# A change to a kernel

A Trainium2 kernel in raw Bass. Each change is traced through the code before it is run; then its result is given, and at the end why.

## The inputs

From the reference program:

~~~python
kernel_name = 'mk_cond_seq_d1_seqx_r4_7206e9'
~~~

The reference program's inputs, by name, type and shape:

~~~text
x: float32 [16, 256, 256]
cond_1024: float32 [16, 256]
L0_cond_W_ada: float32 [256, 256]
L0_cond_b_ada: float32 [256]
L0_cond_ln1_g: float32 [256]
L0_cond_ln1_b: float32 [256]
L0_cond_Wqkv: float32 [3072, 256]
L0_cond_qn_g: float32 [64]
L0_cond_qn_b: float32 [64]
L0_cond_kn_g: float32 [64]
L0_cond_kn_b: float32 [64]
L0_cond_Wout: float32 [256, 1024]
L0_cond_mlp_g: float32 [256]
L0_cond_mlp_b: float32 [256]
L0_cond_Wgate: float32 [8, 256]
L0_cond_fc1s: float32 [8, 1024, 256]
L0_cond_b1s: float32 [8, 1024]
L0_cond_fc2s: float32 [8, 256, 1024]
L0_cond_b2s: float32 [8, 256]
~~~

## The kernel

This version passes the check below. Parts that the changes do not touch are left out, as marked.

~~~python
import numpy as np
import concourse.bass as bass
from concourse import mybir
from contextlib import ExitStack
F32 = mybir.dt.float32
F32R = mybir.dt.float32r
BF16 = mybir.dt.bfloat16
I32 = mybir.dt.int32
U32 = mybir.dt.uint32
ALU = mybir.AluOpType
ACT = mybir.ActivationFunctionType
AX = mybir.AxisListType
P = 128
B, N, D = 16, 256, 256
H, HD = 16, 64
E, DD = 8, 1024
TOK = B * N
CAP = TOK // E
EPS = 1e-5
TT = N // P
DC = D // P
HC = DD // P
UNITS = H // 2
GU = UNITS // 2
GW = GU * 2 * HD
TILES = TOK // P
KT = CAP // P
ROW = D + E
BIG = 4096.0
BITS = 30
STEPS = BITS // 2
UPPER_STEPS = 7
UNROLLED = 4
NEWTON = 3
FIRST_LOOPED, LAST_LOOPED = 2, B - 2
CHUNKS = {(7, 0): ("q", 0), (7, 1): ("k", 0), (0, 0): ("q", 1), (0, 1): ("k", 1), (1, 0): ("v", 0), (1, 1): ("v", 1),
          (3, 0): ("q", 0), (3, 1): ("k", 0), (4, 0): ("q", 1), (4, 1): ("k", 1), (5, 0): ("v", 0), (5, 1): ("v", 1)}
ODD_STEPS = (0, 1, 7)
def group_of(b, hp):
    return b * 2 + (3 if hp == 7 else 1 if hp in ODD_STEPS else 2)
def batch_slots(b):
    cur, nxt, prv = 0 <= b < B, b + 1 < B, 1 <= b <= B
    out = [(hp, pos, name, "act") for (hp, pos), (name, _) in CHUNKS.items() if (cur if hp < 2 else nxt)]
    if prv:
        out += [(0, 2, "wout", "dve"), (6, 0, "tokT", "act"), (6, 1, "gate", "dve")]
    if nxt:
        out += [(1, 2, "xT", "act")]
    return sorted(out)
# ... lines 49 to 51 left out
    def hit(kind, b, key):
        totals[kind] = totals.get(kind, 0) + 1
        table[kind, b, key] = totals[kind]
# ... lines 55 to 76 left out
COUNTS = make_counts()
def through(kind, b, key):
    if isinstance(b, int):
        return COUNTS[kind, b, key]
    first, second = COUNTS[kind, FIRST_LOOPED, key], COUNTS[kind, FIRST_LOOPED + 1, key]
    step = second - first
    assert COUNTS[kind, LAST_LOOPED, key] == first + step * (LAST_LOOPED - FIRST_LOOPED)
    return b * step + (first - step * FIRST_LOOPED)
def bank_free(b, key):
    bi = b if isinstance(b, int) else FIRST_LOOPED + 1
    if ("free", bi, key) not in COUNTS:
        return None
    who, count = COUNTS["free", bi, key]
    if isinstance(b, int):
        return who, count
    who1, c1 = COUNTS["free", bi + 1, key]
    who0, c0 = COUNTS["free", bi - 1, key]
    assert who0 == who1 == who and c1 - count == count - c0
    return who, b * (c1 - count) + (count - (c1 - count) * bi)
def slot_bank(b, key):
    return COUNTS["bank", b if isinstance(b, int) else FIRST_LOOPED, key]
class Need:
    def __init__(self, eng):
        self.eng = eng
    def __call__(self, sem, count):
        if isinstance(count, int) and count <= 0:
            return
        self.eng.wait_ge(sem, count)
def over_batches(eng, batch):
    batch(-1, cur=False, nxt=True, prv=False)
    batch(0, cur=True, nxt=True, prv=False)
    batch(1, cur=True, nxt=True, prv=True)
    with eng.Fori(FIRST_LOOPED, LAST_LOOPED + 1) as b:
        batch(b, cur=True, nxt=True, prv=True)
    batch(B - 1, cur=True, nxt=False, prv=True)
    batch(B, cur=False, nxt=False, prv=True)
def build(nc, x, condT, w_adaT, vecs, w_qkvT, w_outT, w_gateT, experts, b2s, consts, out):
    ctx = ExitStack()
    with ctx:
        place = [ctx]
        def sb(name, shape, dt=F32):
            return place[0].enter_context(nc.sbuf_tensor(name, shape, dt))
        def ps(name, shape):
            return ctx.enter_context(nc.psum_tensor(name, shape, F32))
        def sem(name):
            return ctx.enter_context(nc.semaphore(name))
        rows_dram = nc.dram_tensor("rows_dram", [TOK, ROW], F32, kind="Internal").ap()
        NV = vecs.shape[1]
        NCON = consts.shape[1]
        vec = sb("vec", [P, NV])
        con = sb("con", [P, NCON])
        LN1_G, LN1_B, B_ADA, MLP_G, MLP_B, GQ, BQ, GK, BK = 0, 2, 4, 6, 8, 10, 11, 12, 13
        ident = con[:, 0:P]
# ... lines 130 to 134 left out
        AT = 3 * P + 33
# ... lines 136 to 140 left out
        NH = 4 * GU * 2
# ... lines 142 to 176 left out
        V = [sb(f"V{i}", [P, TT, GW]) for i in range(2)]
# ... lines 178 to 193 left out
        NP = 2 * P
# ... lines 195 to 215 left out
        RA, RB = 32, 16
        AK = P // RB
# ... lines 218 to 228 left out
        got = [sb(f"got{i}", [P, KT, ROW]) for i in range(2)]
        gT = sb("gT", [P, DC, CAP])
        gT_hi = sb("gT_hi", [P, DC, CAP], F32R)
        gT_lo = sb("gT_lo", [P, DC, CAP], F32R)
# ... lines 233 to 237 left out
        tile_b = sb("tile_b", [P, TILES * E], BF16)
        one_a = sb("one_a", [P, RA, TILES * E], BF16)
        one_b = sb("one_b", [P, RB, TILES * E], BF16)
        val_b = sb("val_b", [P, 2, RB, TILES * E], BF16)
# ... lines 242 to 249 left out
        ch = [ps(f"ch{i}", [P, 512]) for i in range(2)]
        mx = ps("mx", [P, 1024])
        sc = ps("sc", [P, 1024])
# ... lines 253 to 298 left out
        dve_step = sem("dve_step")
        free_sem = {"act": act_read, "dve": dve_read}
        class Chain:
            def __init__(self, eng, semaphore, base=0):
                self.eng, self.sem, self.base, self.n = eng, semaphore, base, 0
            def count(self):
                return self.base + self.n
            def base_loop(self, base):
                self.kept, self.base = self.base, self.base + base
            def base_end(self, base):
                self.base = self.kept + base
            def __call__(self, ins):
                self.n += 1
                ins.then_inc(self.sem, 1)
                self.eng.wait_ge(self.sem, self.count())
        logits_ready = sem("logits_ready")
        exp_done = sem("exp_done")
        gates_ready = sem("gates_ready")
        gates_out = sem("gates_out")
        gates_transposed = sem("gates_transposed")
        counted_ready = sem("counted_ready")
        totals_ready = sem("totals_ready")
        n4_ready = sem("n4_ready")
        firsts_ready = sem("firsts_ready")
        rank_ready = sem("rank_ready")
        rank_transposed = sem("rank_transposed")
        hot_ready = sem("hot_ready")
        lists_ready = sem("lists_ready")
        index_a_ready = sem("index_a_ready")
        lists_spread = sem("lists_spread")
        index_ready = sem("index_ready")
        b2_in = sem("b2_in")
        fc_in = [sem(f"fc_in{i}") for i in range(2)]
        gathered = [sem(f"gathered{i}") for i in range(2)]
        scattered = sem("scattered")
        g_transposed = sem("g_transposed")
        gT_ready = sem("gT_ready")
        b1_in = sem("b1_in")
        gT_lo_ready = sem("gT_lo_ready")
        w1_hi_ready = sem("w1_hi_ready")
        first_w1_lo_ready = sem("first_w1_lo_ready")
        first_w2_lo_ready = sem("first_w2_lo_ready")
        w1_lo_ready = sem("w1_lo_ready")
        w2_hi_ready = sem("w2_hi_ready")
        w2_lo_ready = sem("w2_lo_ready")
        y_split = sem("y_split")
        y_hi_ready = sem("y_hi_ready")
        fc1_done = sem("fc1_done")
        gelu_done = sem("gelu_done")
        fc2_done = sem("fc2_done")
        fc2_read = sem("fc2_read")
        y_ready = sem("y_ready")
        block = ctx.enter_context(nc.Block())
        def raw_qk(g, c):
            return (prob[g][:, :] if c == 0 else qn[1][:, 2 * g:2 * g + 2, :].rearrange("p a n -> p (a n)")).rearrange("p (a n) -> p a n", a=2)
        def raw_v(c):
            return V[c][:, :, :].rearrange("p t n -> p (t n)")
        def split_qk(w, g, c):
            return w[:, c, 0:2 * H * HD].rearrange("p (a g n) -> p g a n", a=2, g=2)[:, g, :, :]
        def three_passes(psum, l_hi, l_lo, r_hi, r_lo, first, last):
            nc.tensor.matmul(psum, l_lo, r_hi, start=first, stop=False)
            nc.tensor.matmul(psum, l_hi, r_lo, start=False, stop=False)
            return nc.tensor.matmul(psum, l_hi, r_hi, start=False, stop=last)
        fc2_bank = (sc[:, 0:D], sc[:, 512:512 + D], av[:, 0:D], pq[:, 0:D])
        def over_experts(eng, expert):
            expert(0, 0, 0)
            expert(1, 0, 1)
            with eng.Fori(1, E // 2 - 1) as i:
                expert(i * 2, i, 0)
                expert(i * 2 + 1, i, 1)
            expert(E - 2, E // 2 - 1, 0)
            expert(E - 1, E // 2 - 1, 1)
        def w_lo_wait(eng, layer, e):
            if isinstance(e, int) and e == 0:
                eng.wait_ge((first_w1_lo_ready, first_w2_lo_ready)[layer - 1], 1)
            else:
                eng.wait_ge((w1_lo_ready, w2_lo_ready)[layer - 1], e)
        def is_last(e):
            return isinstance(e, int) and e == E - 1
        def next_pair(pair, par):
            return pair + 1 if par else pair
        def raw_w(par):
            return fcw[par][:, 0:W1], fcw[par][:, W1:W1 + W2]
        def flat(t):
            return t[:, :, :].rearrange("p a n -> p (a n)")
        def store_rows(sp, b):
            Need(sp)(xh2_ready, b)
            r = (rows_dram[bass.ds((b - 1) * N, N)] if not isinstance(b, int)
                 else rows_dram[(b - 1) * N:b * N])
            sp.dma_start(r[:, 0:D].rearrange("(t p) d -> p t d", p=P), xh2[:, :, :]).then_inc(row_out, 16)
        def phase23_sync(sp):
            need = Need(sp)
            sp.wait_ge(logits_ready, 1)
            sp.dma_start(b2_sb[:, :, :].rearrange("p e d -> p (e d)"),
                         b2s.rearrange("(o e) d -> o (e d)", o=1).to_broadcast([P, E * D])).then_inc(b2_in, 16)
            def load(e, par):
                src = experts[e] if isinstance(e, int) else experts[bass.ds(e, 1)].rearrange("o p n -> p (o n)")
                sp.dma_start(fcw[par][:, :], src[:, 0:W1 + W2]).then_inc(fc_in[par], 16)
# ... lines 397 to 401 left out
            store_rows(sp, B)
            def expert(e, par):
                w_lo_wait(sp, 2, e)
                load(e + 2, par)
            expert(0, 0)
            expert(1, 1)
            with sp.Fori(1, E // 2 - 1) as i:
                expert(i * 2, 0)
                expert(i * 2 + 1, 1)
        def phase23_pool(pool):
            w1, w2 = raw_w(0)
            pool.wait_ge(w1_hi_ready, 1)
            nc.gpsimd.tensor_tensor(flat(w1_lo), w1, flat(w1_hi).bitcast(F32), ALU.subtract).then_inc(first_w1_lo_ready, 1)
            pool.wait_ge(w2_hi_ready, 1)
            nc.gpsimd.tensor_tensor(flat(w2_lo[0]), w2, flat(w2_hi[0]).bitcast(F32), ALU.subtract).then_inc(first_w2_lo_ready, 1)
            pool.wait_ge(index_ready, 1)
            pool.wait_ge(gates_out, 16)
            pool.wait_ge(row_out, B * 16)
            pool.wait_ge(tok_out, B * 16)
            def gather(e):
                par = e % 2
                if e >= 2:
                    pool.wait_ge(y_ready, (e - 1) * KT)
                for k in range(KT):
                    nc.gpsimd.indirect_dma_start(
                        out=got[par][:, k, :], out_offset=None, in_=rows_dram,
                        in_offset=bass.IndirectOffsetOnAxis(ap=index[:, e * KT + k:e * KT + k + 1].bitcast(U32), axis=0),
                        compute_op=ALU.bypass).then_inc(gathered[par], 16)
            gather(0)
            gather(1)
            for e in range(E):
                if e >= 1:
                    pool.wait_ge(scattered, 16 * KT * e)
                for k in range(KT):
                    pool.wait_ge(y_ready, e * KT + k + 1)
                    nc.gpsimd.indirect_dma_start(
                        out=out.rearrange("b n d -> (b n) d"),
                        out_offset=bass.IndirectOffsetOnAxis(ap=index[:, e * KT + k:e * KT + k + 1].bitcast(U32), axis=0),
                        in_=yout[e % 2][:, k, :], in_offset=None,
                        compute_op=ALU.add).then_inc(scattered, 16)
                if e + 2 < E:
                    gather(e + 2)
            pool.wait_ge(scattered, 16 * KT * E)
        def phase23_scalar(act):
            act.wait_ge(logits_ready, 1)
            nc.scalar.activation(gates[:, :, :], gates[:, :, :], ACT.Exp).then_inc(exp_done, 1)
            def split_w1(pair, par):
                act.wait_ge(fc_in[par], (pair + 1) * 16)
                nc.scalar.activation(flat(w1_hi), raw_w(par)[0], ACT.Copy).then_inc(w1_hi_ready, 1)
            def split_w2(par):
                nc.scalar.activation(flat(w2_hi[par]), raw_w(par)[1], ACT.Copy).then_inc(w2_hi_ready, 1)
            def tokens(e):
                act.wait_ge(g_transposed, e + 1)
                if not (isinstance(e, int) and e == 0):
                    act.wait_ge(gT_lo_ready, e)
                for dst in (gT_hi, gT):
                    for c in range(DC):
                        ins = nc.scalar.activation(dst[:, c, :], mx[:, c * CAP:(c + 1) * CAP], ACT.Identity,
                                                   bias=vec[:, MLP_B + c:MLP_B + c + 1], scale=vec[:, MLP_G + c:MLP_G + c + 1])
                ins.then_inc(gT_ready, 1)
            split_w1(0, 0)
            split_w2(0)
            tokens(0)
            act.wait_ge(b1_in, 16)
            def expert(e, pair, par):
                for hc in range(HC):
                    act.wait_ge(fc1_done, e * HC + hc + 1)
                    if not (isinstance(e, int) and e == 0 and hc < 2):
                        act.wait_ge(y_split, e * HC + hc - 1)
                    b1 = (b1_sb[:, e, hc:hc + 1] if isinstance(e, int) else flat(b1_sb)[:, bass.ds(e * HC + hc, 1)])
                    nc.scalar.activation(yT[:, hc % 2, :], ch[hc % 2][:, :], ACT.Gelu_apprx_tanh, bias=b1).then_inc(gelu_done, 1)
                if not is_last(e):
                    split_w1(next_pair(pair, par), 1 - par)
                    tokens(e + 1)
                    split_w2(1 - par)
            over_experts(act, expert)
        def phase23_tensor(pe):
            pe.wait_ge(gates_ready, 1)
            for blk in range(2):
                ins = nc.tensor.transpose(mx[:, blk * P:(blk + 1) * P],
                                          gates[:, blk * 16:(blk + 1) * 16, :].rearrange("p t e -> p (t e)"), ident)
            ins.then_inc(gates_transposed, 1)
            def totals(step):
                pe.wait_ge(counted_ready, step)
                nc.tensor.matmul(av[:, 0:3], same_b[:, :], cnt[:, :], start=True, stop=True).then_inc(totals_ready, 1)
            for step in range(UPPER_STEPS):
                totals(step + 1)
            with pe.Fori(0, (STEPS - UPPER_STEPS) // UNROLLED) as i:
                for step in range(UNROLLED):
                    totals(i * UNROLLED + (UPPER_STEPS + step + 1))
            pe.wait_ge(n4_ready, 1)
            nc.tensor.matmul(av[:, 4:8], earlier_tile, n4[:, :], start=True, stop=False)
            nc.tensor.matmul(av[:, 4:8], same_expert, d4[:, :], start=False, stop=True).then_inc(firsts_ready, 1)
            pe.wait_ge(rank_ready, 1)
            for blk in range(2):
                ins = nc.tensor.transpose(mx[:, 512 + blk * P:512 + (blk + 1) * P], rank[:, blk, :], ident)
            ins.then_inc(rank_transposed, 1)
            pe.wait_ge(hot_ready, 1)
            for e in range(E):
                q = 32 * (e % 4)
                for t in range(TILES):
                    c = t * E + e
                    ins = nc.tensor.matmul(ch[e // 4][q:q + RA, 0:2 * RB], one_a[:, :, c], val_b[:, :, :, c].rearrange("p v b -> p (v b)"),
                                           start=(t == 0), stop=(t == TILES - 1))
            ins.then_inc(lists_ready, 1)
            pe.wait_ge(index_a_ready, 1)
            for h in range(2):
                ins = nc.tensor.matmul(pq[:, h * 4 * KT:(h + 1) * 4 * KT], spread_a[:, h, :, :].rearrange("p a b -> p (a b)"), same_tile,
                                       start=True, stop=True)
            ins.then_inc(lists_spread, 1)
            pe.wait_ge(gathered[0], 16 * KT)
            for c in range(DC):
                for k in range(KT):
                    ins = nc.tensor.transpose(mx[:, c * CAP + k * P:c * CAP + (k + 1) * P], got[0][:, k, c * P:(c + 1) * P], ident)
            ins.then_inc(g_transposed, 1)
            def expert(e, pair, par):
                pe.wait_ge(w1_hi_ready, e + 1)
                w_lo_wait(pe, 1, e)
                pe.wait_ge(gT_ready, e + 1)
                pe.wait_ge(gT_lo_ready, e + 1)
                for hc in range(HC):
                    if not (isinstance(e, int) and e == 0 and hc < 2):
                        pe.wait_ge(gelu_done, e * HC + hc - 1)
                    for c in range(DC):
                        cols = slice(hc * P, (hc + 1) * P)
                        ins = three_passes(ch[hc % 2][:, :], w1_hi[:, c, cols], w1_lo[:, c, cols], gT_hi[:, c, :], gT_lo[:, c, :],
                                           c == 0, c == DC - 1)
                    ins.then_inc(fc1_done, 1)
                if not is_last(e):
                    pe.wait_ge(gathered[1 - par], (next_pair(pair, par) + 1) * (16 * KT))
                    for c in range(DC):
                        for k in range(KT):
                            ins = nc.tensor.transpose(mx[:, c * CAP + k * P:c * CAP + (k + 1) * P], got[1 - par][:, k, c * P:(c + 1) * P], ident)
                    ins.then_inc(g_transposed, 1)
                pe.wait_ge(w2_hi_ready, e + 1)
                w_lo_wait(pe, 2, e)
                for k in range(KT):
                    if not (isinstance(e, int) and e == 0):
                        pe.wait_ge(fc2_read, (e - 1) * KT + k + 1)
                    for hc in range(HC):
                        if k == 0:
                            pe.wait_ge(y_split, e * HC + hc + 1)
                        rows = slice(k * P, (k + 1) * P)
                        ins = three_passes(fc2_bank[k], yT_hi[:, hc, rows], yT_lo[:, hc, rows], w2_hi[par][:, hc, :], w2_lo[par][:, hc, :],
                                           hc == 0, hc == HC - 1)
                    ins.then_inc(fc2_done, 1)
            over_experts(pe, expert)
        def phase23_vector(dve, chain, last_rows):
            V_ = nc.vector
            thr_i = kept[:, 3:4].bitcast(I32)
            dve.wait_ge(dve_read, 2 * B)
            chain(V_.tensor_reduce(top[:, :], logit[:, :, :], AX.X, ALU.max))
            top3 = top[:, :].rearrange("p (t o) -> p t o", o=1).to_broadcast([P, TILES, E])
            V_.tensor_tensor(gates[:, :, :], logit[:, :, :], top3, ALU.subtract).then_inc(logits_ready, 1)
            dve.wait_ge(exp_done, 1)
            chain(V_.tensor_reduce(top[:, :], gates[:, :, :], AX.X, ALU.add))
            chain(V_.reciprocal(top[:, :], top[:, :]))
            V_.tensor_tensor(gates[:, :, :], gates[:, :, :], top3, ALU.mult).then_inc(gates_ready, 1)
            V_.memset(zeros[:, :], 0.0)
            V_.tensor_copy(tile_b[:, :].rearrange("p (t e) -> p t e", e=E),
# ... lines 562 to 569 left out
            def search_step(of, totals):
                chain(V_.tensor_tensor(trial[:, :], bits[:, :], thr_i.to_broadcast([P, 3]), ALU.bitwise_or))
                for k in range(3):
                    ins = V_.tensor_scalar(hit[:, k, :], of, trial[:, k:k + 1].bitcast(F32), 0.0, ALU.is_ge, ALU.add, accum_out=cnt[:, k:k + 1])
                ins.then_inc(counted_ready, 1)
                chain(V_.tensor_scalar(bits[:, :], bits[:, :], 2, None, ALU.logical_shift_right))
                dve.wait_ge(totals_ready, totals)
                chain(V_.scalar_tensor_tensor(kept[:, 0:3], av[:, 0:3], CAP - 0.5, trial[:, :].bitcast(F32), ALU.is_ge, ALU.mult))
                chain(V_.tensor_reduce(kept[:, 3:4], kept[:, :], AX.X, ALU.max))
# ... lines 579 to 589 left out
            chain(V_.tensor_scalar(equal[:, :, :], gT_[:, :, :], t_, None, ALU.is_equal))
            V_.tensor_reduce(n4[:, 0:2], above[:, :, :], AX.X, ALU.add)
            chain(V_.tensor_reduce(n4[:, 2:4], equal[:, :, :], AX.X, ALU.add))
            for i in range(3):
                ins = V_.tensor_tensor(d4[:, i + 1:i + 2], d4[:, i:i + 1], n4[:, i:i + 1], ALU.add)
                if i < 2:
                    chain(ins)
            ins.then_inc(n4_ready, 1)
            dve.wait_ge(firsts_ready, 1)
            chain(V_.tensor_scalar(first4[:, :], av[:, 4:8], -1.0, None, ALU.add))
            for blk in range(2):
                V_.tensor_tensor_scan(rank_a[:, blk, :], above[:, blk, :], zeros[:, :], first4[:, blk:blk + 1], ALU.add, ALU.add)
                ins = V_.tensor_tensor_scan(rank_e[:, blk, :], equal[:, blk, :], zeros[:, :], first4[:, 2 + blk:3 + blk], ALU.add, ALU.add)
            chain(ins)
            V_.tensor_tensor(rank_a[:, :, :], rank_a[:, :, :], above[:, :, :], ALU.mult)
            chain(V_.tensor_tensor(rank_e[:, :, :], rank_e[:, :, :], equal[:, :, :], ALU.mult))
            V_.tensor_tensor(rank_a[:, :, :], rank_a[:, :, :], rank_e[:, :, :], ALU.add)
            chain(V_.tensor_tensor(above[:, :, :], above[:, :, :], equal[:, :, :], ALU.add))
            chain(V_.tensor_scalar(above[:, :, :], above[:, :, :], -BIG, BIG, ALU.mult, ALU.add))
            V_.tensor_tensor(rank[:, :, :], rank_a[:, :, :], above[:, :, :], ALU.add).then_inc(rank_ready, 1)
            dve.wait_ge(rank_transposed, 1)
            chain(V_.tensor_copy(rank_i[:, :], mx[:, 512:512 + NP]))
            V_.tensor_scalar(rank_hi[:, :], rank_i[:, :], 4, None, ALU.logical_shift_right)
            chain(V_.tensor_scalar(rank_lo[:, :], rank_i[:, :], RB - 1, None, ALU.bitwise_and))
            V_.tensor_copy(rank_hi_b[:, :], rank_hi[:, :])
            chain(V_.tensor_copy(rank_lo_b[:, :], rank_lo[:, :]))
            for b in range(RB):
                ins = V_.tensor_scalar(one_b[:, b, :], rank_lo_b[:, :], float(b), None, ALU.is_equal)
            chain(ins)
            V_.tensor_scalar(val_b[:, 0, :, :], one_b[:, :, :], partno, None, ALU.mult)
            V_.tensor_tensor(val_b[:, 1, :, :], one_b[:, :, :],
                             tile_b[:, :].rearrange("p (o n) -> p o n", o=1).to_broadcast([P, RB, TILES * E]), ALU.mult)
            for a in range(RA):
                ins = V_.tensor_scalar(one_a[:, a, :], rank_hi_b[:, :], float(a), None, ALU.is_equal)
            ins.then_inc(hot_ready, 1)
            last_rows()
            dve.wait_ge(lists_ready, 1)
            for h in range(2):
                ins = V_.tensor_copy(parts[:, h, :], ch[h][:, RB:2 * RB])
            chain(ins)
            for h in range(2):
                ins = V_.scalar_tensor_tensor(index_a[:, h, :], parts[:, h, :], float(P), ch[h][:, 0:RB], ALU.mult, ALU.add)
            chain(ins)
            for h in range(2):
                ins = V_.tensor_tensor(spread_a[:, h, :, :], index_a[:, h, :].rearrange("p (o b) -> p o b", o=1).to_broadcast([P, AK, RB]),
                                       same_low_a.rearrange("p (a o) -> p a o", o=1).to_broadcast([P, AK, RB]), ALU.mult)
            ins.then_inc(index_a_ready, 1)
            dve.wait_ge(lists_spread, 1)
            V_.tensor_copy(index[:, :], pq[:, 0:E * KT]).then_inc(index_ready, 1)
            dve.wait_ge(b2_in, 16)
            def low_part(lo, full, hi, ready):
                V_.tensor_tensor(lo, full, hi.bitcast(F32), ALU.subtract).then_inc(ready, 1)
            dve.wait_ge(gT_ready, 1)
            low_part(flat(gT_lo), flat(gT), flat(gT_hi), gT_lo_ready)
            def expert(e, pair, par):
                for hc in range(HC):
                    dve.wait_ge(gelu_done, e * HC + hc + 1)
                    V_.tensor_copy(yT_hi[:, hc, :], yT[:, hc % 2, :]).then_inc(y_hi_ready, 1)
                    dve.wait_ge(y_hi_ready, e * HC + hc + 1)
                    low_part(yT_lo[:, hc, :], yT[:, hc % 2, :], yT_hi[:, hc, :], y_split)
                if not is_last(e):
                    w1, w2 = raw_w(1 - par)
                    dve.wait_ge(w1_hi_ready, e + 2)
                    low_part(flat(w1_lo), w1, flat(w1_hi), w1_lo_ready)
                    dve.wait_ge(gT_ready, e + 2)
                    low_part(flat(gT_lo), flat(gT), flat(gT_hi), gT_lo_ready)
                    dve.wait_ge(w2_hi_ready, e + 2)
                    low_part(flat(w2_lo[1 - par]), w2, flat(w2_hi[1 - par]), w2_lo_ready)
                for k in range(KT):
                    dve.wait_ge(fc2_done, e * KT + k + 1)
                    if k == 0 and not (isinstance(e, int) and e < 2):
                        dve.wait_ge(scattered, (e - 1) * (16 * KT))
                    b2 = b2_sb[:, e, :] if isinstance(e, int) else flat(b2_sb)[:, bass.ds(e * D, D)]
                    w = (got[par][:, k, D + e:D + e + 1] if isinstance(e, int) else got[par][:, k, bass.ds(e + D, 1)])
                    V_.tensor_tensor(ysum[:, k % 2, :], fc2_bank[k], b2, ALU.add).then_inc(fc2_read, 1)
                    dve.wait_ge(fc2_read, e * KT + k + 1)
                    V_.tensor_scalar(yout[par][:, k, :], ysum[:, k % 2, :], w, None, ALU.mult).then_inc(y_ready, 1)
            over_experts(dve, expert)
        POOL_CHUNKS = 1
        def times_rstd(eng, par, c):
            r = rstd[par][:, c * 8:(c + 1) * 8].rearrange("p (h o) -> p h o", o=1).to_broadcast([P, 8, HD])
            return eng.tensor_tensor(qn[par][:, c, :].rearrange("p (h d) -> p h d", d=HD),
                                     raw[:, c, :].rearrange("p (h d) -> p h d", d=HD), r, ALU.mult)
        def sync_batch(sp):
            need = Need(sp)
            def batch(b, cur, nxt, prv):
                if nxt and not (isinstance(b, int) and b < 0):
                    need(xh_ready, b + 1)
                    sp.dma_start(x_sb[:, :, :], x[bass.ds(b + 1, 1)].rearrange("o (t p) d -> p (o t) d", p=P)
                                 if not isinstance(b, int) else x[b + 1].rearrange("(t p) d -> p t d", p=P)).then_inc(x_in, 16)
                if prv:
                    need(dve_read, through("dve", b, (0, 2)))
                    dst = (out[bass.ds(b - 1, 1)].rearrange("o (t p) d -> p (o t) d", p=P)
                           if not isinstance(b, int) else out[b - 1].rearrange("(t p) d -> p t d", p=P))
                    sp.dma_start(dst, tok[:, :, :]).then_inc(tok_out, 16)
                if cur:
# ... lines 686 to 692 left out
        def _(sp):
# ... lines 694 to 696 left out
            sp.dma_start(wada_sb[:, :, :], w_adaT).then_inc(cond_in, 16)
            sp.dma_start(vec[:, :], vecs).then_inc(cond_in, 16)
            for g in range(2):
                for c in range(DC):
# ... lines 701 to 709 left out
        @block.gpsimd
        def _(pool):
            need = Need(pool)
            for i in range(2):
                nc.gpsimd.memset(q_hi[i][:, :, :].bitcast(F32), 0.0).then_inc(pads_ready, 1)
                nc.gpsimd.memset(q_lo[i][:, :, :].bitcast(F32), 0.0).then_inc(pads_ready, 1)
            nc.gpsimd.memset(ones[:, :], 1.0).then_inc(pads_ready, 1)
            for c in range(DC):
                pool.wait_ge(wv_hi_ready, c + 1)
                ins = nc.gpsimd.tensor_tensor(w_lo[:, c, 2 * H * HD:], raw_v(c), w_hi[:, c, 2 * H * HD:].bitcast(F32), ALU.subtract)
                ins.then_inc(w_lo_rest_ready, 1)
            for c in range(DC):
                pool.wait_ge(wqk_hi_ready, DC + c + 1)
                nc.gpsimd.tensor_tensor(split_qk(w_lo, 1, c), raw_qk(1, c), split_qk(w_hi, 1, c).bitcast(F32),
                                        ALU.subtract).then_inc(w_lo_rest_ready, 1)
            def split_wout(pair):
                pool.wait_ge(wsmall_in, 32)
                nc.gpsimd.tensor_copy(wo_hi[:, pair, :], wo_sb[:, pair, :]).then_inc(wo_ready, 1)
                pool.wait_ge(wo_ready, 2 * pair + 1)
                nc.gpsimd.tensor_tensor(wo_lo[:, pair, :], wo_sb[:, pair, :], wo_hi[:, pair, :].bitcast(F32), ALU.subtract).then_inc(wo_ready, 1)
            def batch(b, cur, nxt, prv):
                def normalise(hp, c):
                    par = 1 if hp == 0 else 0
                    g = b * 2 + (1 if hp == 0 else 2)
                    if c == 0:
                        need(rstd_ready, through("newton", b, hp))
                        need(qk_transposed, (g - 1) * GU)
                    ins = times_rstd(nc.gpsimd, par, c)
                    if c == POOL_CHUNKS - 1:
                        ins.then_inc(qn_pool_ready, 1)
                for hp in range(UNITS):
                    u = b * UNITS + hp
                    par = (hp + 1) % 2
                    if (cur and hp > 0) or (hp == 0 and prv):
                        need(prob_ready, u)
                        need(attended, u - 2)
                        pr = prob[(hp - 1) % 2][:, :].rearrange("p (h t n) -> p h t n", h=2, t=TT)
                        nc.gpsimd.tensor_tensor(prob_sum[(hp - 1) % 2][:, :, :], pr[:, :, 0, :], pr[:, :, 1, :], ALU.add).then_inc(prob_summed, 1)
                    if (cur and nxt) or (cur and hp < UNITS - 1) or (nxt and hp == UNITS - 1):
                        need(qk_evacuated, u + 2)
                        need(scored, u)
                        f, lo, hi = qkT[par], q_lo[par], q_hi[par]
                        nc.gpsimd.tensor_tensor(k_lo[par][:, :], f[:, N:2 * N], k_hi[par][:, :].bitcast(F32), ALU.subtract).then_inc(k_split, 1)
                        nc.gpsimd.tensor_tensor(lo[0:64, 0, :], f[0:64, 0:N], hi[0:64, 0, :].bitcast(F32), ALU.subtract)
                        need(k_split, u + 2)
                        nc.gpsimd.tensor_tensor(lo[64:128, 1, :], f[64:128, 0:N], hi[64:128, 1, :].bitcast(F32), ALU.subtract).then_inc(lo_ready, 1)
                        need(lo_ready, u + 2)
                        nc.gpsimd.tensor_tensor(held_p[:, 3:4], partno, partno, ALU.add)
                    if (cur and hp > 1) or (hp == 0 and prv):
                        for pair in ((hp - 2,) if hp else (UNITS - 2, UNITS - 1)):
                            need(normed, u - 1 if pair != UNITS - 1 else u)
                            nc.gpsimd.tensor_tensor(o_lo[:, pair, :], oT[pair % 2][:, :], o_hi[:, pair, :].bitcast(F32), ALU.subtract).then_inc(o_split, 1)
                    if hp == 1 and cur:
                        normalise(0, 0)
# ... lines 764 to 769 left out
        @block.scalar
        def _(act):
            need = Need(act)
            act.wait_ge(cond_in, 48)
            nc.scalar.activation(sig[:, :, :], condT_sb[:, :, :], ACT.Tanh, scale=0.5).then_inc(tanh_done, 1)
            def weights_high(g):
                for c in range(DC):
                    act.wait_ge(w_centred, DC * g + c + 1)
                    nc.scalar.activation(split_qk(w_hi, g, c), raw_qk(g, c), ACT.Copy).then_inc(wqk_hi_ready, 1)
                if g == 0:
                    act.wait_ge(wv_in, DC * 16)
                    for c in range(DC):
                        nc.scalar.activation(w_hi[:, c, 2 * H * HD:], raw_v(c), ACT.Copy).then_inc(wv_hi_ready, 1)
# ... lines 783 to 797 left out
            def batch(b, cur, nxt, prv):
                for hp in range(UNITS):
# ... lines 800 to 803 left out
                    if ahead:
# ... lines 805 to 812 left out
                        nc.scalar.activation(k_hi[par][:, :], pq[:, N:2 * N], ACT.Identity,
                                             bias=vec[:, BK:BK + 1], scale=vec[:, GK:GK + 1]).then_inc(hi_ready, 1)
                        need(lo_ready, u)
                        nc.scalar.activation(qkT[par][:, 0:N], pq[:, 0:N], ACT.Identity,
                                             bias=vec[:, BQ:BQ + 1], scale=vec[:, GQ:GQ + 1])
                        nc.scalar.activation(qkT[par][:, N:2 * N], pq[:, N:2 * N], ACT.Identity,
                                             bias=vec[:, BK:BK + 1], scale=vec[:, GK:GK + 1]).then_inc(qk_evacuated, 1)
                    if isinstance(b, int) and b < 0 and hp in (2, 5):
                        weights_high(0 if hp == 2 else 1)
                    if live:
                        chunk(b, hp, 0)
                    if hp == 6 and prv:
                        need(slot_filled, through("slot", b, (6, 0)))
                        nc.scalar.activation(tokT[:, :, :].rearrange("p c n -> p (c n)"),
                                             ch[slot_bank(b, (6, 0))][:, :], ACT.Copy).then_inc(act_read, 1)
                    if cur:
                        need(scored, u + 1)
                        need(attended, u - 1)
                        nc.scalar.activation(prob[hp % 2][:, :], sc[:, :], ACT.Exp, scale=HD ** -0.5).then_inc(prob_ready, 1)
                    if live:
                        chunk(b, hp, 1)
# ... lines 834 to 845 left out
        def rsqrt(chain, n, dst):
            v, y, a = var[:, 0:n], ny[:, 0:n], na[:, 0:n]
            half = var_half[:, 0:n]
            chain(nc.vector.tensor_scalar(half, v.bitcast(I32), 1, None, ALU.logical_shift_right))
            chain(nc.vector.tensor_scalar(y.bitcast(I32), half, -1.0, float(0x5F3759DF), ALU.mult, ALU.add))
            for r in range(NEWTON):
                chain(nc.vector.scalar_tensor_tensor(a, y, -0.5, y, ALU.mult, ALU.mult))
                chain(nc.vector.tensor_tensor(a, a, v, ALU.mult))
                if r < NEWTON - 1:
                    chain(nc.vector.scalar_tensor_tensor(y, a, 1.5, y, ALU.add, ALU.mult))
                else:
                    nc.vector.scalar_tensor_tensor(dst[:, 0:n], a, 1.5, y, ALU.add, ALU.mult).then_inc(rstd_ready, 1)
        @block.vector
        def _(dve):
# ... lines 860 to 863 left out
            def silu_of_condition():
                dve.wait_ge(tanh_done, 1)
                chain(nc.vector.scalar_tensor_tensor(sig[:, :, :], sig[:, :, :], 1.0, condT_sb[:, :, :], ALU.add, ALU.mult))
                nc.vector.tensor_scalar(silu[:, :, :], sig[:, :, :], 0.5, None, ALU.mult).then_inc(silu_ready, 1)
                dve.wait_ge(con_in, 16)
                nc.vector.tensor_scalar(neg_ident[:, :], ident, -1.0, None, ALU.mult).then_inc(consts_ready, 1)
                nc.vector.tensor_copy(same_b[:, :], same_expert).then_inc(consts_ready, 1)
            def shift():
                dve.wait_ge(shift_done, 1)
                for c in range(DC):
                    ins = nc.vector.tensor_scalar(bias1[:, c, :], av[:, c * B:(c + 1) * B], vec[:, B_ADA + c:B_ADA + c + 1],
                                                  vec[:, LN1_B + c:LN1_B + c + 1], ALU.add, ALU.add)
                ins.then_inc(bias1_ready, 1)
            def centre(g, c):
                w4 = raw_qk(g, c).rearrange("p a (h d) -> p (a h) d", d=HD)
                means = w_means[:, 2 * g + c, :]
                dve.wait_ge(wqk_in[g][c], 16)
                chain(nc.vector.tensor_reduce(means, w4, AX.X, ALU.add))
                chain(nc.vector.tensor_scalar(means, means, 1.0 / HD, None, ALU.mult))
                nc.vector.tensor_tensor(w4, w4, means.rearrange("p (h o) -> p h o", o=1).to_broadcast([P, 2 * GU * 2, HD]),
                                        ALU.subtract).then_inc(w_centred, 1)
            def first_low_parts():
                for c in range(DC):
                    dve.wait_ge(wqk_hi_ready, c + 1)
                    nc.vector.tensor_tensor(split_qk(w_lo, 0, c), raw_qk(0, c), split_qk(w_hi, 0, c).bitcast(F32),
                                            ALU.subtract).then_inc(w_lo_first_ready, 1)
            def row_stats(rows, at):
                for t in range(TT):
                    ins = nc.vector.bn_stats(bn[:, at + t, :], rows[:, t, :])
                ins.then_inc(dve_step, 1)
                chain.n += 1
                dve.wait_ge(dve_step, chain.count())
                nc.vector.memset(held_v[:, :], 0.0)
                for t in range(TT):
                    ins = nc.vector.bn_aggr(mv[:, at + t, :], bn[:, at + t, :])
                chain(ins)
            def token_rows(b):
                need(rstd_ready, through("newton", b, 4))
                need(row_out, (b - 1) * 16)
                for t in range(TT):
                    ins = nc.vector.tensor_scalar(xh2[:, t, :], tok[:, t, :], mv[:, 2 + t, 0:1],
                                                  rstd[0][:, NH + 2 + t:NH + 3 + t], ALU.subtract, ALU.mult)
                ins.then_inc(xh2_ready, 1)
            def last_rows():
                row_stats(tok, 2)
                chain(nc.vector.tensor_scalar(var[:, NH + 2:NH + 4], mv[:, 2:4, 1], EPS, None, ALU.add))
                rsqrt(chain, NH + 4, rstd[0])
                token_rows(B)
            def head_sums(b, hp, pos):
                name, t = CHUNKS[hp, pos]
                c = 2 * t + pos
                need(act_read, through("act", b, (hp, pos)))
                nc.vector.tensor_reduce(ssum[:, c * 8:(c + 1) * 8],
                                        sq[c % 2][:, :].rearrange("p (h d) -> p h d", d=HD), AX.X, ALU.add).then_inc(chunk_summed, 1)
            def batch(b, cur, nxt, prv):
                last_entry = isinstance(b, int) and b == B
                for hp in range(UNITS):
                    u = b * UNITS + hp
                    if hp == 1 and prv:
# ... lines 923 to 926 left out
                        nc.vector.tensor_tensor(tok[:, :, :].rearrange("p t d -> p (t d)"), ch[slot_bank(b, (0, 2))][:, :],
                                                xr_sb[:, :, :].rearrange("p t d -> p (t d)"), ALU.add).then_inc(dve_read, 1)
                    if isinstance(b, int) and b < 0 and hp == 2:
                        silu_of_condition()
# ... lines 931 to 933 left out
                    if hp == 2 and nxt:
                        need(act_read, through("act", b, (1, 2)))
                        chain(nc.vector.tensor_copy(hT_hi[:, :, :], hT[:, :, :]))
                        nc.vector.tensor_tensor(hT_lo[:, :, :], hT[:, :, :], hT_hi[:, :, :].bitcast(F32), ALU.subtract).then_inc(hT_split, 1)
                    if isinstance(b, int) and b < 0 and hp == 2:
                        first_low_parts()
# ... lines 940 to 949 left out
                    if (cur and hp > 0) or (hp == 0 and prv):
# ... lines 951 to 954 left out
                        o = oT[(hp - 1) % 2]
                        nc.vector.tensor_tensor(o[:, :], av[:, 0:N], rec[:, :], ALU.mult).then_inc(divided, 1)
                        need(divided, u)
                        if hp == 1 and prv:
# ... lines 959 to 966 left out
                    if hp == 6 and prv:
                        need(slot_filled, through("slot", b, (6, 1)))
                        dst = (logit[:, (b - 1) * TT:b * TT, :].rearrange("p t e -> p (t e)") if isinstance(b, int)
                               else logit[:, :, :].rearrange("p t e -> p (t e)")[:, bass.ds((b - 1) * TT * E, TT * E)])
                        nc.vector.tensor_copy(dst, ch[slot_bank(b, (6, 1))][:, 0:TT * E]).then_inc(dve_read, 1)
                    if (cur and nxt) or (cur and hp < UNITS - 1) or (nxt and hp == UNITS - 1):
                        need(pre_scored, u + 2)
# ... lines 974 to 1000 left out
            def counted(b, cur, nxt, prv):
                before = chain.n
                if not isinstance(b, int):
                    chain.base = (b - FIRST_LOOPED) * per
                batch(b, cur, nxt, prv)
                if not isinstance(b, int):
                    assert chain.n - before == per, chain.n - before
                    chain.base = per * (LAST_LOOPED - FIRST_LOOPED)
            over_batches(dve, counted)
            phase23_vector(dve, chain, last_rows)
        @block.tensor
        def _(pe):
            need = Need(pe)
            pe.wait_ge(cond_in, 48)
            pe.wait_ge(silu_ready, 1)
            for mc in range(DC):
                for c in range(DC):
                    ins = nc.tensor.matmul(av[:, mc * B:(mc + 1) * B], wada_sb[:, c, mc * P:(mc + 1) * P], silu[:, c, :],
                                           start=(c == 0), stop=(c == DC - 1))
            ins.then_inc(shift_done, 1)
            pe.wait_ge(consts_ready, 2)
            def take_bank(b, key):
                free = bank_free(b, key)
                if free:
                    need(free_sem[free[0]], free[1])
                return ch[slot_bank(b, key)]
            def chunk(b, hp, pos):
# ... lines 1028 to 1042 left out
                ins.then_inc(slot_filled, 1)
            def transposed(bank, rows):
                for c in range(DC):
                    for t in range(TT):
                        ins = nc.tensor.transpose(bank[:, c * N + t * P:c * N + (t + 1) * P], rows[:, t, c * P:(c + 1) * P], ident)
                ins.then_inc(slot_filled, 1)
# ... lines 1049 to 1140 left out
def kernel(**inputs):
# ... lines 1142 to 1144 left out
    def by_partition(w):
        return np.ascontiguousarray(w.reshape(-1, P, w.shape[-1]).transpose(1, 0, 2))
    def columns(v):
        return v.reshape(-1, P).T
# ... lines 1149 to 1172 left out
    aps = [nc.dram_tensor(k, v.shape, F32, kind="ExternalInput").ap() for k, v in arrays.items()]
    out = nc.dram_tensor("out", (B, N, D), F32, kind="ExternalOutput").ap()
# ... lines 1175 to 1178 left out
~~~

## The check

Each version is built for the chip and then run in the instruction-level simulator with its race detector on. The run must end, and the outputs must be finite and agree with the reference within bounds. A version can fail by a data race, a semaphore race, a deadlock, NaN or inf, wrong values, a read of memory that it has not written, or a refusal by the build. The simulator fills memory that was never written with NaN and refuses most reads of bytes that still belong to an earlier tile. The race detector takes semaphore waits and drains, with what follows from them, as order. Queue order serves between TensorE's matmuls and transposes, except in the row-tile case below; on another engine it does not order a compute instruction's write after an earlier compute instruction's read, whatever the distance. It also counts as data races, when nothing orders them, two engines on one PSUM bank and 32-partition quadrant, reads included; two matmuls from different row tiles of one tiling mode into one bank and quadrant; and two Pool instructions in which different Q7 cores both read or both write the same 16 partitions, the cores being counted from each operand's start partition. A wait on an engine's compute instruction covers its earlier compute instructions. Most reads of SBUF or PSUM bytes last written under another tensor's name are refused, padding included.

## Change 1, to the kernel above

~~~diff
--- before.py
+++ after.py
@@ -322,6 +322,8 @@
         firsts_ready = sem("firsts_ready")
         rank_ready = sem("rank_ready")
         rank_transposed = sem("rank_transposed")
+        one_b_ready = sem("one_b_ready")
+        tile_val_ready = sem("tile_val_ready")
         hot_ready = sem("hot_ready")
         lists_ready = sem("lists_ready")
         index_a_ready = sem("index_a_ready")
@@ -330,6 +332,10 @@
         b2_in = sem("b2_in")
         fc_in = [sem(f"fc_in{i}") for i in range(2)]
         gathered = [sem(f"gathered{i}") for i in range(2)]
+        first_gathered = [sem(f"first_gathered{k}") for k in range(KT)]
+        first_transposed = sem("first_transposed")
+        first_hi_ready = sem("first_hi_ready")
+        first_full = sem("first_full")
         scattered = sem("scattered")
         g_transposed = sem("g_transposed")
         gT_ready = sem("gT_ready")
@@ -359,6 +365,10 @@
             nc.tensor.matmul(psum, l_lo, r_hi, start=first, stop=False)
             nc.tensor.matmul(psum, l_hi, r_lo, start=False, stop=False)
             return nc.tensor.matmul(psum, l_hi, r_hi, start=False, stop=last)
+        def par_base(par):
+            return 1 if par else 0
+        def first_rows(k):
+            return (ch[0][:, 0:D], ch[1][:, 0:D], sc[:, 0:D], sc[:, 512:512 + D])[k]
         fc2_bank = (sc[:, 0:D], sc[:, 512:512 + D], av[:, 0:D], pq[:, 0:D])
         def over_experts(eng, expert):
             expert(0, 0, 0)
@@ -414,6 +424,10 @@
             nc.gpsimd.tensor_tensor(flat(w1_lo), w1, flat(w1_hi).bitcast(F32), ALU.subtract).then_inc(first_w1_lo_ready, 1)
             pool.wait_ge(w2_hi_ready, 1)
             nc.gpsimd.tensor_tensor(flat(w2_lo[0]), w2, flat(w2_hi[0]).bitcast(F32), ALU.subtract).then_inc(first_w2_lo_ready, 1)
+            pool.wait_ge(one_b_ready, 1)
+            nc.gpsimd.tensor_tensor(val_b[:, 1, :, :], one_b[:, :, :],
+                                    tile_b[:, :].rearrange("p (o n) -> p o n", o=1).to_broadcast([P, RB, TILES * E]),
+                                    ALU.mult).then_inc(tile_val_ready, 1)
             pool.wait_ge(index_ready, 1)
             pool.wait_ge(gates_out, 16)
             pool.wait_ge(row_out, B * 16)
@@ -426,7 +440,7 @@
                     nc.gpsimd.indirect_dma_start(
                         out=got[par][:, k, :], out_offset=None, in_=rows_dram,
                         in_offset=bass.IndirectOffsetOnAxis(ap=index[:, e * KT + k:e * KT + k + 1].bitcast(U32), axis=0),
-                        compute_op=ALU.bypass).then_inc(gathered[par], 16)
+                        compute_op=ALU.bypass).then_inc(first_gathered[k] if isinstance(e, int) and e == 0 else gathered[par], 16)
             gather(0)
             gather(1)
             for e in range(E):
@@ -451,9 +465,8 @@
             def split_w2(par):
                 nc.scalar.activation(flat(w2_hi[par]), raw_w(par)[1], ACT.Copy).then_inc(w2_hi_ready, 1)
             def tokens(e):
-                act.wait_ge(g_transposed, e + 1)
-                if not (isinstance(e, int) and e == 0):
-                    act.wait_ge(gT_lo_ready, e)
+                act.wait_ge(g_transposed, e)
+                act.wait_ge(gT_lo_ready, e)
                 for dst in (gT_hi, gT):
                     for c in range(DC):
                         ins = nc.scalar.activation(dst[:, c, :], mx[:, c * CAP:(c + 1) * CAP], ACT.Identity,
@@ -461,7 +474,12 @@
                 ins.then_inc(gT_ready, 1)
             split_w1(0, 0)
             split_w2(0)
-            tokens(0)
+            for k in range(KT):
+                act.wait_ge(first_transposed, k + 1)
+                for c in range(DC):
+                    ins = nc.scalar.activation(gT[:, c, k * P:(k + 1) * P], first_rows(k)[:, c * P:(c + 1) * P], ACT.Identity,
+                                               bias=vec[:, MLP_B + c:MLP_B + c + 1], scale=vec[:, MLP_G + c:MLP_G + c + 1])
+                ins.then_inc(first_full, 1)
             act.wait_ge(b1_in, 16)
             def expert(e, pair, par):
                 for hc in range(HC):
@@ -497,9 +515,10 @@
                 ins = nc.tensor.transpose(mx[:, 512 + blk * P:512 + (blk + 1) * P], rank[:, blk, :], ident)
             ins.then_inc(rank_transposed, 1)
             pe.wait_ge(hot_ready, 1)
-            for e in range(E):
-                q = 32 * (e % 4)
-                for t in range(TILES):
+            pe.wait_ge(tile_val_ready, 1)
+            for t in range(TILES):
+                for e in range(E):
+                    q = 32 * (e % 4)
                     c = t * E + e
                     ins = nc.tensor.matmul(ch[e // 4][q:q + RA, 0:2 * RB], one_a[:, :, c], val_b[:, :, :, c].rearrange("p v b -> p (v b)"),
                                            start=(t == 0), stop=(t == TILES - 1))
@@ -509,15 +528,16 @@
                 ins = nc.tensor.matmul(pq[:, h * 4 * KT:(h + 1) * 4 * KT], spread_a[:, h, :, :].rearrange("p a b -> p (a b)"), same_tile,
                                        start=True, stop=True)
             ins.then_inc(lists_spread, 1)
-            pe.wait_ge(gathered[0], 16 * KT)
-            for c in range(DC):
-                for k in range(KT):
-                    ins = nc.tensor.transpose(mx[:, c * CAP + k * P:c * CAP + (k + 1) * P], got[0][:, k, c * P:(c + 1) * P], ident)
-            ins.then_inc(g_transposed, 1)
+            for k in range(KT):
+                pe.wait_ge(first_gathered[k], 16)
+                for c in range(DC):
+                    ins = nc.tensor.transpose(first_rows(k)[:, c * P:(c + 1) * P], got[0][:, k, c * P:(c + 1) * P], ident)
+                ins.then_inc(first_transposed, 1)
             def expert(e, pair, par):
                 pe.wait_ge(w1_hi_ready, e + 1)
                 w_lo_wait(pe, 1, e)
-                pe.wait_ge(gT_ready, e + 1)
+                if not (isinstance(e, int) and e == 0):
+                    pe.wait_ge(gT_ready, e)
                 pe.wait_ge(gT_lo_ready, e + 1)
                 for hc in range(HC):
                     if not (isinstance(e, int) and e == 0 and hc < 2):
@@ -528,7 +548,7 @@
                                            c == 0, c == DC - 1)
                     ins.then_inc(fc1_done, 1)
                 if not is_last(e):
-                    pe.wait_ge(gathered[1 - par], (next_pair(pair, par) + 1) * (16 * KT))
+                    pe.wait_ge(gathered[1 - par], (next_pair(pair, par) + par_base(1 - par)) * (16 * KT))
                     for c in range(DC):
                         for k in range(KT):
                             ins = nc.tensor.transpose(mx[:, c * CAP + k * P:c * CAP + (k + 1) * P], got[1 - par][:, k, c * P:(c + 1) * P], ident)
@@ -615,10 +635,9 @@
             chain(V_.tensor_copy(rank_lo_b[:, :], rank_lo[:, :]))
             for b in range(RB):
                 ins = V_.tensor_scalar(one_b[:, b, :], rank_lo_b[:, :], float(b), None, ALU.is_equal)
-            chain(ins)
+            ins.then_inc(one_b_ready, 1)
+            dve.wait_ge(one_b_ready, 1)
             V_.tensor_scalar(val_b[:, 0, :, :], one_b[:, :, :], partno, None, ALU.mult)
-            V_.tensor_tensor(val_b[:, 1, :, :], one_b[:, :, :],
-                             tile_b[:, :].rearrange("p (o n) -> p o n", o=1).to_broadcast([P, RB, TILES * E]), ALU.mult)
             for a in range(RA):
                 ins = V_.tensor_scalar(one_a[:, a, :], rank_hi_b[:, :], float(a), None, ALU.is_equal)
             ins.then_inc(hot_ready, 1)
@@ -639,8 +658,13 @@
             dve.wait_ge(b2_in, 16)
             def low_part(lo, full, hi, ready):
                 V_.tensor_tensor(lo, full, hi.bitcast(F32), ALU.subtract).then_inc(ready, 1)
-            dve.wait_ge(gT_ready, 1)
-            low_part(flat(gT_lo), flat(gT), flat(gT_hi), gT_lo_ready)
+            for k in range(KT):
+                rows = slice(k * P, (k + 1) * P)
+                dve.wait_ge(first_full, k + 1)
+                V_.tensor_copy(gT_hi[:, :, rows], gT[:, :, rows]).then_inc(first_hi_ready, 1)
+                dve.wait_ge(first_hi_ready, k + 1)
+                ins = V_.tensor_tensor(gT_lo[:, :, rows], gT[:, :, rows], gT_hi[:, :, rows].bitcast(F32), ALU.subtract)
+            ins.then_inc(gT_lo_ready, 1)
             def expert(e, pair, par):
                 for hc in range(HC):
                     dve.wait_ge(gelu_done, e * HC + hc + 1)
@@ -651,7 +675,7 @@
                     w1, w2 = raw_w(1 - par)
                     dve.wait_ge(w1_hi_ready, e + 2)
                     low_part(flat(w1_lo), w1, flat(w1_hi), w1_lo_ready)
-                    dve.wait_ge(gT_ready, e + 2)
+                    dve.wait_ge(gT_ready, e + 1)
                     low_part(flat(gT_lo), flat(gT), flat(gT_hi), gT_lo_ready)
                     dve.wait_ge(w2_hi_ready, e + 2)
                     low_part(flat(w2_lo[1 - par]), w2, flat(w2_hi[1 - par]), w2_lo_ready)
~~~

### Trace

1. Diff in order.
 - New semaphores: one_b_ready, tile_val_ready, four first_gathered[k], first_transposed, first_hi_ready, first_full; nine in all.
 - Helpers par_base and first_rows(k) = ch[0], ch[1], sc columns 0:256, sc columns 512:768.
 - Pool takes over the val_b[:, 1] product and signals tile_val_ready.
 - gather(0) signals first_gathered[k], not gathered[0].
 - ACT: the g_transposed wait in tokens(e) drops by one; tokens(0) becomes a four-block loop into gT only.
 - PE: list matmuls run t outer, e inner, with a tile_val_ready wait; the expert 0 transposes go to first_rows; the gT_ready and gathered waits are renumbered.
 - DVE: chain(ins) becomes one_b_ready; the val_b[:, 1] product goes; gT_hi and gT_lo are made per block; the gT_ready wait drops from e + 2 to e + 1.

2. The Pool product. It reads one_b and tile_b and writes val_b[:, 1, :, :]. Both inputs and the output are SBUF, so Pool may touch them. `ins.then_inc(one_b_ready, 1)` sits on the last of the 16 one_b writes, and a wait on it covers the earlier DVE instructions, the tile_b copy included. DVE meanwhile reads one_b and writes val_b[:, 0], disjoint bytes. PE reads both halves after hot_ready (DVE) and tile_val_ready (Pool). All Pool operands span P partitions, so each Q7 core keeps to its own 16. Any older user of these bytes that DVE was ordered behind is also behind one_b_ready.

3. Does the removed chain leave a hole? DVE now does `dve.wait_ge(one_b_ready, 1)` before reading one_b. Chain keeps its own count n, so one call fewer shifts later targets consistently; the `per` assertion concerns only the batch loop. rank_hi_b and rank_lo_b are covered by the chained copy above.

4. New cycle? PE at the lists needs Pool, which first needs w1_hi_ready and w2_hi_ready from ACT, which needs fc_in[0] from sync. The placing of load(0, 0) is in left-out lines. The printed sync order then has store_rows(B), fed by last_rows on DVE, which runs before `dve.wait_ge(lists_ready, 1)` and needs nothing of PE's lists. No printed line closes a cycle.

5. List matmuls interleaved. At t = 0, e = 0..3 start groups in ch[0] at partitions 0, 32, 64, 96; e = 4..7 do so in ch[1]. At t = 1 each adds with start=False, up to t = 31. Does the start for e = 1 clear the bits of e = 0? The Trainium skill's PSUM page gives the zero region as the bank times the quadrants written; with M = RA = 32 each output is exactly one quadrant, and groups in different quadrants of one bank are independent. The contraction covers all 128 rows, so there is one row tile and the column tiles may share the bank. The last instruction is t = 31, e = 7, and lists_ready there covers the rest. Each group still sums 32 terms.

6. Gather counts. k = 0..3 of expert 0 each have their own semaphore, reaching 16. gathered[0] then gets 64 for each of experts 2, 4, 6; gathered[1] gets 64 for each of 1, 3, 5, 7. PE waits:
 - e = 0: gathered[1] >= (0 + 1) * 64, gather(1).
 - e = 1: gathered[0] >= (1 + 0) * 64, gather(2).
 - e = 4, pair 2: gathered[1] >= 192, gather(5).
 - e = 5: gathered[0] >= 192, gather(6).
 - e = 6: gathered[1] >= 256, gather(7).
 Can two gathers on one semaphore mix? gather(4) waits y_ready >= 12, past expert 2's use of gather(2). gather(3) waits y_ready >= 8, past expert 1. They do not overlap.

7. Expert 0's transposes. Block k writes [128, 256] fp32, 1 KiB, in its own bank. Prior users of ch: the DVE part and index_a reads, before index_a_ready, on which PE waited. Prior reader of sc: ACT's Exp of the last batch, before exp_done and gates_ready. While ACT reads block 0 in ch[0], PE writes ch[1] and then sc, so no bank has two engines. first_transposed is on the c = 1 transpose of each block. ACT reads columns c*P to gT[:, c, k*P:...], matching the transposed got[0][:, k, c*P:...].

8. gT_hi and gT_lo for expert 0. first_full is k + 1 after both c writes. DVE copies gT to gT_hi (F32R, as yT_hi is made), waits first_hi_ready k + 1, then subtracts. gT_lo_ready becomes 1 at the fourth subtract, covering the earlier blocks. PE's expert(0) waits gT_lo_ready >= 1, so gT_hi, gT_lo, and ACT's reads of ch and sc are finished before fc1 writes ch[0] or fc2 writes sc. Skipping gT_ready at e = 0 loses nothing, because no tokens call precedes it.
 The av and pq banks in expert 0: av's read by DVE precedes rank_ready; pq's read is on index_ready, which Pool waits before the gathers.

9. Steady counts. g_transposed is e + 1 after expert e's transposes; gT_ready is e after tokens(e); gT_lo_ready is e + 1 once expert e's low part is ready.
 - tokens(1): waits g_transposed >= 1 and gT_lo_ready >= 1. The former comes after fc1 of expert 0, so gT_hi is free; the latter follows DVE's reads of gT, and ACT's own first gT writes through first_full 4.
 - DVE in expert 0: gT_ready >= 1 is tokens(1), and it implies fc1 of expert 0 is done, so gT_lo is free.
 - PE in expert 1: gT_ready >= 1, gT_lo_ready >= 2; it then overwrites mx after ACT has read it.
 - Expert 4: 4, 5; expert 7: 7, 8. The last tokens(7) brings gT_ready to 7. No wait exceeds its final count.
 The first mx write now happens in expert 0. DVE's rank_i read from mx precedes hot_ready, so it is ordered. The gate read from mx is in left-out lines, ahead of the search in DVE's queue; any DVE read there is covered too.

10. Reuse of got[0]: gather(2) waits y_ready >= 4. Those DVE steps follow fc2_done, which follows PE's transposes of got[0]; the weight column reads precede the last y_ready. DVE's weight reads are behind all four first_gathered waits through PE. Closed.

11. Weighing. Each renumbered count agrees at both ends and in the loop, and every moved write has a wait. The riskiest access is the interleaved accumulation in ch[0] and ch[1], closed by `q = 32 * (e % 4)` with RA = 32. Next is PE's overwrite of ch and sc in expert 0, closed by `pe.wait_ge(gT_lo_ready, e + 1)`. Left-out loads and allocations are the remaining doubt. The forecast is a pass.

Verdict before the run: it passes the check (chance of passing: 88 in 100).

### Result

The version passed the check. It also gave the right result on a Trainium2 chip.

## Why change 1 passed

A near version failed with a data race:

~~~text
PsumBankConflict: PSUM bank conflict (core 0): Activation READ(ch0) and the earlier DVE READ(ch0) both use PSUM bank 1, partitions 0-31, and nothing orders them: the earlier instruction is DVE instruction #1698 and engine Activation is only synchronized with DVE instructions through #1696.
[cut]
~~~

From that version to this one:

~~~diff
--- before.py
+++ after.py
@@ -478,7 +478,7 @@
                 act.wait_ge(first_transposed, k + 1)
                 for c in range(DC):
-                    ins = nc.scalar.activation(gT_hi[:, c, k * P:(k + 1) * P], first_rows(k)[:, c * P:(c + 1) * P], ACT.Identity,
+                    ins = nc.scalar.activation(gT[:, c, k * P:(k + 1) * P], first_rows(k)[:, c * P:(c + 1) * P], ACT.Identity,
                                                bias=vec[:, MLP_B + c:MLP_B + c + 1], scale=vec[:, MLP_G + c:MLP_G + c + 1])
-                ins.then_inc(first_hi_ready, 1)
+                ins.then_inc(first_full, 1)
             act.wait_ge(b1_in, 16)
             def expert(e, pair, par):
@@ -537,7 +537,5 @@
                 pe.wait_ge(w1_hi_ready, e + 1)
                 w_lo_wait(pe, 1, e)
-                if isinstance(e, int) and e == 0:
-                    pe.wait_ge(first_hi_ready, KT)
-                else:
+                if not (isinstance(e, int) and e == 0):
                     pe.wait_ge(gT_ready, e)
                 pe.wait_ge(gT_lo_ready, e + 1)
@@ -663,10 +661,6 @@
             for k in range(KT):
                 rows = slice(k * P, (k + 1) * P)
-                dve.wait_ge(first_transposed, k + 1)
-                for c in range(DC):
-                    ins = V_.tensor_scalar(gT[:, c, rows], first_rows(k)[:, c * P:(c + 1) * P], vec[:, MLP_G + c:MLP_G + c + 1],
-                                           vec[:, MLP_B + c:MLP_B + c + 1], ALU.mult, ALU.add)
-                ins.then_inc(first_full, 1)
                 dve.wait_ge(first_full, k + 1)
+                V_.tensor_copy(gT_hi[:, :, rows], gT[:, :, rows]).then_inc(first_hi_ready, 1)
                 dve.wait_ge(first_hi_ready, k + 1)
                 ins = V_.tensor_tensor(gT_lo[:, :, rows], gT[:, :, rows], gT_hi[:, :, rows].bitcast(F32), ALU.subtract)
~~~

The place most easily broken is the expert 0 block in `ch[0]`, `ch[1]` and the two `sc` banks, where PE writes a transpose and another engine reads it. In the near version both ACT and DVE waited only on `first_transposed`: ACT evacuated `first_rows(k)` into `gT_hi`, and DVE evacuated the same columns into `gT`. Nothing ordered the two reads. The message names that kind of pair: "Activation READ(ch0) and the earlier DVE READ(ch0)" on bank 1, partitions 0-31, with ACT synchronized with DVE only through #1696 while the read is #1698; likely these are the two `first_rows(0)` reads.

The rule is in the message, in the stated check ("reads included") and in the Trainium skill's PSUM page, which reports that reads by ScalarE and VectorE on one bank and quadrant collide on the chip.

In this version ACT alone reads the bank, `ins = nc.scalar.activation(gT[:, c, k * P:(k + 1) * P], first_rows(k)...`, and signals `first_full`. DVE waits `dve.wait_ge(first_full, k + 1)` and then works on `gT` in SBUF. The PE's later writes to these banks follow `pe.wait_ge(gT_lo_ready, e + 1)`, which follows every `first_full`, so the removed `first_hi_ready` wait on PE is not missed.

The trace in hindsight. The forecast was right. Steps 7 and 8 decided it: step 7 found no bank with two engines during the transposes, and step 8 ordered DVE's split behind `first_full` and PE's reuse behind `gT_lo_ready`. Step 7 compared ACT only with PE; that DVE no longer reads `first_rows(k)` appears only through step 8's account of the DVE lines, and step 11 ranked the interleaved accumulation as riskier than this shared read. The recounted waits hold: `gathered[1]` 64, 192, 256 and `gathered[0]` 64, 192. Step 4 rested partly on the left-out placing of `load(0, 0)`, and step 9 on the left-out DVE read of the transposed gates; the pass settles both for the simulator, and the correct chip run agrees.

To carry over. When a change moves PSUM evacuation between ScalarE and VectorE, check that no two engines read the same bank and 32-partition quadrant behind only a common producer's semaphore; let one engine evacuate and the other work from the SBUF copy behind a wait.
